# Prefetch of batch 1's natural-layout context and reordering of vector, scalar and pool work where phase C hands over to phase D

A Trainium2 kernel in raw Bass, reviewed for correctness before it was run.

## The reference

~~~python
import numpy as np
import jax
import jax.numpy as jnp
def _softmax(x, axis=-1):
    return jax.nn.softmax(x, axis=axis)
def _gelu(x):
    return jax.nn.gelu(x, approximate=True)
def _silu(x):
    return jax.nn.silu(x)
def _sigmoid(x):
    return jax.nn.sigmoid(x)
def _layernorm(x, axis=-1, eps=1e-05):
    m = jnp.mean(x, axis=axis, keepdims=True)
    v = jnp.var(x, axis=axis, keepdims=True)
    return (x - m) / jnp.sqrt(v + eps)
def _scatter_add(tgt, idx, src, axis=0):
    return tgt.at[idx].add(src)
def _segment_sum(src, seg, n):
    return jax.ops.segment_sum(src, seg, n)
kernel_name = 'mk_flamingo_gated_d2_seqx_r4_b92ee8'
def setup_inputs(seed: int=0):
    np.random.seed(seed)
    _w = jnp.asarray
    def _rec_inputs():
        import jax
        import jax.numpy as jnp
        _rk = jax.random.key(seed)
        x = -0.0005207 + 1.001 * jax.random.normal(jax.random.fold_in(_rk, 1), (16, 112, 1024), jnp.float32)
        _lenS = 112 - jax.random.randint(jax.random.fold_in(_rk, 7), (16,), 0, max(1, 112 // 4) + 1, jnp.int32)
        _lenS2 = 375 - jax.random.randint(jax.random.fold_in(_rk, 8), (16,), 0, max(1, 375 // 4) + 1, jnp.int32)
        _ctx_4096P = jax.random.normal(jax.random.fold_in(_rk, 11), (16, 16, 1024), jnp.float32)
        _ctx_4096c = jax.random.dirichlet(jax.random.fold_in(_rk, 511), 0.3 * jnp.ones((16,), jnp.float32), (16, 375))
        _ctx_4096t = jnp.einsum('bsk,bkd->bsd', _ctx_4096c, _ctx_4096P)
        _ctx_4096t = _ctx_4096t * jax.lax.rsqrt(jnp.mean(jnp.square(_ctx_4096t)) + 1e-12) * 0.953939
        ctx_4096 = -0.00010331 + 0.999899 * (_ctx_4096t + 0.3 * jax.random.normal(jax.random.fold_in(_rk, 611), (16, 375, 1024), jnp.float32))
        _g = jax.random.normal(jax.random.fold_in(_rk, 9001), (2, 2), jnp.float32)
        _g = jnp.sign(_g) * jnp.maximum(jnp.abs(_g), 1.0) + (_g == 0) * 1.0
        g_xattn = _g[0]
        g_ffn = _g[1]
        return (x, ctx_4096, g_xattn, g_ffn)
    x, ctx_4096, g_xattn, g_ffn = _rec_inputs()
    def _L0_xattn_setup():
        import jax, jax.numpy as jnp
        import numpy as np
        B, Q, D = (8, 64, 1024)
        CTX = 1024
        H, KV, HD = (16, 4, 96)
        G = H // KV
        key = jax.random.key(seed)
        ks = jax.random.split(key, 6)
        s = 0.02
        return {'latents': jax.random.normal(ks[0], (B, Q, D), jnp.float32), 'context': jax.random.normal(ks[1], (B, CTX, D), jnp.float32), 'Wq': jax.random.normal(ks[2], (H * HD, D), jnp.float32) * s, 'Wk': jax.random.normal(ks[3], (KV * HD, D), jnp.float32) * s, 'Wv': jax.random.normal(ks[4], (KV * HD, D), jnp.float32) * s, 'Wo': jax.random.normal(ks[5], (D, H * HD), jnp.float32) * s}
    _L0_xattn_all = _L0_xattn_setup()
    _L0_xattn_in = {k: v for k, v in _L0_xattn_all.items() if k in ('Wq', 'Wk', 'Wv', 'Wo')}
    del _L0_xattn_all
    def _L0_ffn_setup():
        import jax, jax.numpy as jnp
        import numpy as np
        BLOCK_SIZE = 16
        FP4_VALUES = jnp.array([0.0, 0.5, 1.0, 1.5, 2.0, 3.0, 4.0, 6.0, -0.0, -0.5, -1.0, -1.5, -2.0, -3.0, -4.0, -6.0], dtype=jnp.float32)
        def dequantize_nvfp4_sim(weight_q, weight_scales, block_size=BLOCK_SIZE):
            O, I = weight_q.shape
            vals = FP4_VALUES[weight_q]
            w = vals.reshape(O, I // block_size, block_size) * weight_scales[:, :, None]
            return w.reshape(O, I)
        key = jax.random.key(seed)
        k1, k2, k3 = jax.random.split(key, 3)
        O, I = (1024, 1024)
        x = jax.random.normal(k1, (2, 256, I), dtype=jnp.float32)
        weight_scales = jax.random.uniform(k2, (O, I // BLOCK_SIZE), dtype=jnp.float32, minval=0.01, maxval=1.0)
        weight_q = jax.random.randint(k3, (O, I), 0, 16, dtype=jnp.int32)
        return {'x': x, 'weight_scales': weight_scales, 'weight_q': weight_q}
    _L0_ffn_all = _L0_ffn_setup()
    _L0_ffn_in = {k: v for k, v in _L0_ffn_all.items() if k in ('weight_scales', 'weight_q')}
    del _L0_ffn_all
    def _L1_xattn_setup():
        import jax, jax.numpy as jnp
        import numpy as np
        TEXT_DIM = 1024
        FEATURE_DIM = 1024
        def _xavier_uniform(key, shape):
            fan_in, fan_out = (shape[1], shape[0])
            limit = float(np.sqrt(6.0 / (fan_in + fan_out)))
            return jax.random.uniform(key, shape, jnp.float32, -limit, limit)
        key = jax.random.key(seed)
        k1, k2, k3, k4 = jax.random.split(key, 4)
        text = jax.random.normal(k1, (8, 512, TEXT_DIM), jnp.float32)
        features = jax.random.normal(k2, (8, 144, FEATURE_DIM), jnp.float32)
        Wq = _xavier_uniform(k3, (FEATURE_DIM, TEXT_DIM))
        bq = jnp.zeros((FEATURE_DIM,), jnp.float32)
        Wk = _xavier_uniform(k4, (FEATURE_DIM, FEATURE_DIM))
        bk = jnp.zeros((FEATURE_DIM,), jnp.float32)
        return {'text': text, 'features': features, 'Wq': Wq, 'bq': bq, 'Wk': Wk, 'bk': bk}
    _L1_xattn_all = _L1_xattn_setup()
    _L1_xattn_in = {k: v for k, v in _L1_xattn_all.items() if k in ('Wq', 'bq', 'Wk', 'bk')}
    del _L1_xattn_all
    def _L1_ffn_setup():
        import jax, jax.numpy as jnp
        import numpy as np
        RANKS = (8, 16, 32, 64)
        TOPK = 1
        SCALING = 1.0 / 4
        key = jax.random.key(seed)
        ks = jax.random.split(key, 7)
        D_IN, D_OUT, MAX_R, N_RANKS = (1024, 1024, 64, len(RANKS))
        B_, S_ = (4, 512)
        return {'hidden_states': jax.random.normal(ks[0], (B_, S_, D_IN), jnp.float32), 'W': jax.random.normal(ks[1], (D_OUT, D_IN), jnp.float32) * 0.02, 'b': jax.random.normal(ks[2], (D_OUT,), jnp.float32) * 0.02, 'A': jax.random.normal(ks[3], (MAX_R, D_IN), jnp.float32) * 0.02, 'B': jnp.zeros((D_OUT, MAX_R), jnp.float32) + jax.random.normal(ks[4], (D_OUT, MAX_R), jnp.float32) * 0.02, 'gate_w': jax.random.normal(ks[5], (N_RANKS, D_IN), jnp.float32) * 0.02, 'gate_b': jax.random.normal(ks[6], (N_RANKS,), jnp.float32) * 0.02}
    _L1_ffn_all = _L1_ffn_setup()
    _L1_ffn_in = {k: v for k, v in _L1_ffn_all.items() if k in ('W', 'b', 'A', 'B', 'gate_w', 'gate_b')}
    del _L1_ffn_all
    return {'x': x, 'ctx_4096': ctx_4096, 'g_xattn': g_xattn, 'g_ffn': g_ffn, 'L0_xattn_Wq': _L0_xattn_in['Wq'], 'L0_xattn_Wk': _L0_xattn_in['Wk'], 'L0_xattn_Wv': _L0_xattn_in['Wv'], 'L0_xattn_Wo': _L0_xattn_in['Wo'], 'L0_ffn_weight_scales': _L0_ffn_in['weight_scales'], 'L0_ffn_weight_q': _L0_ffn_in['weight_q'], 'L1_xattn_Wq': _L1_xattn_in['Wq'], 'L1_xattn_bq': _L1_xattn_in['bq'], 'L1_xattn_Wk': _L1_xattn_in['Wk'], 'L1_xattn_bk': _L1_xattn_in['bk'], 'L1_ffn_W': _L1_ffn_in['W'], 'L1_ffn_b': _L1_ffn_in['b'], 'L1_ffn_A': _L1_ffn_in['A'], 'L1_ffn_B': _L1_ffn_in['B'], 'L1_ffn_gate_w': _L1_ffn_in['gate_w'], 'L1_ffn_gate_b': _L1_ffn_in['gate_b']}
def reference(x, ctx_4096, g_xattn, g_ffn, L0_xattn_Wq, L0_xattn_Wk, L0_xattn_Wv, L0_xattn_Wo, L0_ffn_weight_scales, L0_ffn_weight_q, L1_xattn_Wq, L1_xattn_bq, L1_xattn_Wk, L1_xattn_bk, L1_ffn_W, L1_ffn_b, L1_ffn_A, L1_ffn_B, L1_ffn_gate_w, L1_ffn_gate_b):
    import jax
    import jax.numpy as jnp
    def _L0_xattn_ref(latents, context, Wq, Wk, Wv, Wo):
        import jax, jax.numpy as jnp
        import numpy as np
        B, Q, D = (8, 64, 1024)
        CTX = 1024
        H, KV, HD = (16, 4, 96)
        G = H // KV
        b, q_len, _ = latents.shape
        hidden = jnp.concatenate([context, latents], axis=1)
        s_len = hidden.shape[1]
        q = (latents @ Wq.T).reshape(b, q_len, H, HD)
        k = (hidden @ Wk.T).reshape(b, s_len, KV, HD)
        v = (hidden @ Wv.T).reshape(b, s_len, KV, HD)
        q = q.transpose(0, 2, 1, 3).reshape(b, KV, G, q_len, HD)
        k = k.transpose(0, 2, 1, 3)
        v = v.transpose(0, 2, 1, 3)
        scale = 1.0 / jnp.sqrt(jnp.asarray(HD, q.dtype))
        scores = jnp.einsum('bkgqd,bksd->bkgqs', q, k) * scale
        attn = jax.nn.softmax(scores.astype(jnp.float32), axis=-1).astype(q.dtype)
        out = jnp.einsum('bkgqs,bksd->bkgqd', attn, v)
        out = out.reshape(b, H, q_len, HD).transpose(0, 2, 1, 3).reshape(b, q_len, H * HD)
        return out @ Wo.T
    def _L0_ffn_ref(x, weight_scales, weight_q):
        import jax, jax.numpy as jnp
        import numpy as np
        BLOCK_SIZE = 16
        FP4_VALUES = jnp.array([0.0, 0.5, 1.0, 1.5, 2.0, 3.0, 4.0, 6.0, -0.0, -0.5, -1.0, -1.5, -2.0, -3.0, -4.0, -6.0], dtype=jnp.float32)
        def dequantize_nvfp4_sim(weight_q, weight_scales, block_size=BLOCK_SIZE):
            O, I = weight_q.shape
            vals = FP4_VALUES[weight_q]
            w = vals.reshape(O, I // block_size, block_size) * weight_scales[:, :, None]
            return w.reshape(O, I)
        w = dequantize_nvfp4_sim(weight_q, weight_scales).astype(jnp.bfloat16)
        x_bf16 = x.astype(jnp.bfloat16)
        out = jnp.einsum('bsi,oi->bso', x_bf16, w)
        return out.astype(x.dtype)
    def _L1_xattn_ref(text, features, Wq, bq, Wk, bk):
        import jax, jax.numpy as jnp
        import numpy as np
        TEXT_DIM = 1024
        FEATURE_DIM = 1024
        def _xavier_uniform(key, shape):
            fan_in, fan_out = (shape[1], shape[0])
            limit = float(np.sqrt(6.0 / (fan_in + fan_out)))
            return jax.random.uniform(key, shape, jnp.float32, -limit, limit)
        Q = jnp.einsum('btx,dx->btd', text, Wq) + bq
        K = jnp.einsum('bpx,dx->bpd', features, Wk) + bk
        scale = 1.0 / jnp.sqrt(jnp.asarray(K.shape[-1], K.dtype))
        scores = jnp.einsum('btd,bpd->btp', Q, K) * scale
        attn = jax.nn.softmax(scores, axis=-1)
        attended = jnp.einsum('btp,bpd->btd', attn, features)
        return attended
    def _L1_ffn_ref(hidden_states, W, b, A, B, gate_w, gate_b):
        import jax, jax.numpy as jnp
        import numpy as np
        RANKS = (8, 16, 32, 64)
        TOPK = 1
        SCALING = 1.0 / 4
        bsz, seq, d_in = hidden_states.shape
        out = jnp.einsum('bsd,od->bso', hidden_states, W) + b
        x = hidden_states.reshape(-1, d_in)
        scores = x @ gate_w.T + gate_b
        probs = jax.nn.softmax(scores, axis=-1)
        routing_weights, selected = jax.lax.top_k(probs, TOPK)
        routing_weights = routing_weights / jnp.sum(routing_weights, axis=-1, keepdims=True)
        lora_outputs = jnp.stack([x @ A[:r, :].T @ B[:, :r].T for r in RANKS], axis=1)
        sel = jnp.take_along_axis(lora_outputs, selected[:, :, None], axis=1)
        final = jnp.sum(sel * routing_weights[:, :, None], axis=1)
        return out + final.reshape(bsz, seq, -1)
    x = x + jnp.tanh(g_xattn[0]) * _L0_xattn_ref(_layernorm(x, axis=-1), ctx_4096, L0_xattn_Wq, L0_xattn_Wk, L0_xattn_Wv, L0_xattn_Wo)
    x = x + jnp.tanh(g_ffn[0]) * _L0_ffn_ref(_layernorm(x, axis=-1), L0_ffn_weight_scales, L0_ffn_weight_q)
    x = x + jnp.tanh(g_xattn[1]) * _L1_xattn_ref(_layernorm(x, axis=-1), ctx_4096, L1_xattn_Wq, L1_xattn_bq, L1_xattn_Wk, L1_xattn_bk)
    x = x + jnp.tanh(g_ffn[1]) * _L1_ffn_ref(_layernorm(x, axis=-1), L1_ffn_W, L1_ffn_b, L1_ffn_A, L1_ffn_B, L1_ffn_gate_w, L1_ffn_gate_b)
    return x
_drawn_inputs = setup_inputs
def setup_inputs(seed=0):
    import zlib
    import numpy as np
    out = dict(_drawn_inputs(seed))
    spreads = {'g_ffn': (-1.0, 0.6), 'L1_xattn_bq': (0.0, 2.0), 'L1_xattn_bk': (0.0, 2.0)}
    factors = {'L1_xattn_Wq': 8.0,
     'L1_xattn_Wk': 8.0,
     'L1_ffn_W': 4.385,
     'L1_ffn_b': 64.0,
     'L1_ffn_A': 8.0,
     'L1_ffn_B': 8.0,
     'L1_ffn_gate_w': 8.0,
     'L1_ffn_gate_b': 34.626}
    for name, (base, spread) in spreads.items():
        noise = np.random.default_rng([zlib.crc32(name.encode()), seed]).standard_normal(out[name].shape)
        drawn = base * np.exp(spread * noise) if base else spread * noise
        out[name] = jnp.asarray(drawn.astype(out[name].dtype))
    for name, factor in factors.items():
        out[name] = (out[name] * factor).astype(out[name].dtype)
    return out
~~~

## The kernel before

This version passed the check below.

Parts that the change does not touch are left out, as marked.

~~~python
from contextlib import ExitStack
import concourse.bass as bass
from concourse import mybir
F32 = mybir.dt.float32
F16 = mybir.dt.float16
BF16 = mybir.dt.bfloat16
I32 = mybir.dt.int32
ALU = mybir.AluOpType
ACT = mybir.ActivationFunctionType
AX = mybir.AxisListType
P = 128
B, Q, D = 16, 112, 1024
S = 375
R = B * Q
TILES = R // P
KD = D // P
H, KV, HD = 16, 4, 96
G = H // KV
QW, KW = H * HD, KV * HD
WA = QW + 2 * KW
KO = QW // P
KO_EARLY = 8
SA = S + Q
STEPS = 16
SPLIT_AT = 7
LR = 64
NG = 4
RANKS = (8, 16, 32, 64)
CH = [(0, 128), (128, 128), (256, 119)]
HALF = 512
RING = 4
EPS = 1e-5
WS = 64.0
MS = 16.0
PASSES = ((0, 0), (0, 1), (1, 0))
# ... lines 36 to 51 left out
def layernorm(sb, sem, name, neg_half):
# ... lines 53 to 61 left out
    def measure(dve, x, n, t):
# ... lines 63 to 67 left out
        dve.wait_ge(aggr_done, t + 1)
        dve.tensor_scalar(var_eps[0:n, :], mean_var[0:n, 1:2], EPS, None, ALU.add).then_inc(var_ready, 1)
    def root(pool, n, t):
        pool.wait_ge(var_ready, t + 1)
# ... lines 72 to 76 left out
def build(nc, x, ctx_nat, ctx_t, gates, wa, wo, q4, sc4, wq1, wk1, bq1, bk1, w1, b1, wag, wb, gate_b, out):
    qk_s = nc.dram_tensor("qk_scratch", [2, HD, H + KV, R], F16).ap()
    v_s = nc.dram_tensor("v_scratch", [R, 2, KW], F16).ap()
    o_s = nc.dram_tensor("o_scratch", [2, QW, R], F16).ap()
    t_s = nc.dram_tensor("t_scratch", [2, P, KD, R], F16).ap()
    x2_s = nc.dram_tensor("x2_scratch", [R, D + 4], F32).ap()
    w4_s = nc.dram_tensor("w4_scratch", [P, KD * D], BF16).ap()
    with ExitStack() as whole:
        def alloc(scope):
            def sb(name, shape, dt):
                return scope.enter_context(nc.sbuf_tensor(name, shape, dt))
            def pb(name, shape, dt):
                return scope.enter_context(nc.psum_tensor(name, shape, dt))
            return sb, pb
        used = []
        def sem(name):
            used.append(nc.alloc_semaphore(name=name))
            return used[-1]
        def retire_semaphores():
            for s in used:
                nc.gpsimd.sem_clear(s)
                nc.release_semaphore(s)
# ... lines 99 to 108 left out
        with ExitStack() as mid:
# ... lines 110 to 115 left out
            with ExitStack() as aw:
# ... lines 117 to 121 left out
                def early_sem(name):
                    early.append(nc.alloc_semaphore(name=name))
# ... lines 124 to 127 left out
                with ExitStack() as st:
# ... lines 129 to 140 left out
                    BANKS = 8
# ... lines 142 to 152 left out
                    MAIN, LAST = slice(0, HD), slice(HD, P)
# ... lines 154 to 181 left out
                    M_PIECES, EARLY_PIECES = 2 * KD, 16
                    PER_ROW = (len(pieces) - M_PIECES - EARLY_PIECES) // (2 * KD - BANKS)
# ... lines 184 to 212 left out
                    def _(act):
# ... lines 214 to 216 left out
                        act.wait_ge(small_loaded, 48)
                        act.activation(tg[:, :], gate_in[:, :], ACT.Tanh).then_inc(tanh_ready, 1)
                        def high(n):
                            act.wait_ge(loaded[n % RING], 16 * (n // RING + 1))
# ... lines 221 to 241 left out
                    def _(dve):
# ... lines 243 to 263 left out
                        dve.wait_ge(tanh_ready, 1)
                        dve.tensor_scalar(tg_wo[:, :], tg[:, 0:1], 1.0 / WS, None, ALU.mult).then_inc(tanh_scaled, 1)
                        dve.tensor_scalar(tg_w1[:, :], tg[:, 3:4], 1.0 / WS, None, ALU.mult).then_inc(tanh_scaled, 1)
                        for n in range(M_PIECES, M_PIECES + EARLY_PIECES):
                            low(n)
# ... lines 269 to 335 left out
                ctx_raw = whole.enter_context(nc.sbuf_tensor("ctx_raw", [P, KD, S], F32, side="right"))
                cT = whole.enter_context(nc.sbuf_tensor("cT", [P, 2, 2, KD, S + 1], F16, side="right"))
                qk_stored = [nc.alloc_semaphore(name=f"a_qk_stored{i}") for i in range(3)]
                v_stored = [nc.alloc_semaphore(name=f"a_v_stored{i}") for i in range(2)]
                w4_stored = [nc.alloc_semaphore(name=f"a_w4_stored{i}") for i in range(2)]
                raw_loaded = nc.alloc_semaphore(name="b_raw_loaded")
                split_hi, split_lo = nc.alloc_semaphore(name="b_split_hi"), nc.alloc_semaphore(name="b_split_lo")
# ... lines 343 to 355 left out
                GT = 2
                GROUPS = TILES // GT
                TRIPLES = (H + KV) // G
                BLOCKS = GT + (G - 1) * TRIPLES
                PR, HB = 4, 3
                W4N = 2 * KD
                DEQ_PARTS = 6
                TURNS_AT = (5, 10)
                SPLIT_GROUP = GROUPS - 2
                with ExitStack() as st:
# ... lines 366 to 451 left out
                    def a_scalar(act):
# ... lines 453 to 457 left out
                        for n in range(GROUPS * BLOCKS):
# ... lines 459 to 462 left out
                            elif (c - GT) % (G - 1) == 0:
                                T = TRIPLES * g + (c - GT) // (G - 1)
# ... lines 465 to 550 left out
            wo_early = whole.enter_context(nc.sbuf_tensor("wo_early", [P, 2, KO_EARLY, D], F16, side="right"))
            wkv_flat = wkv_p.rearrange("p l k c -> p (l k c)")
            WO_LATE = 2 * (KO - KO_EARLY) * D
# ... lines 554 to 568 left out
            with ExitStack() as st:
# ... lines 570 to 601 left out
                WO_SPLIT = [2 * n + 1 for n in range(KO_EARLY)] + [2 * KO_EARLY + 1 + 3 * n for n in range(KO - KO_EARLY)]
                WO_LOAD = [0, 1] + [at + 1 for at in WO_SPLIT[:-2]]
# ... lines 604 to 606 left out
                KEYS = [(Q + a, n) for a, n in CH] + [(0, Q)]
                BLOCK = 3 * KD
                READ_AT = (2, 4, 6, 9, 12, 15)
                TOP_AT = 7
                TURN_AT = 13
                OUT_AT = STEPS - KO // 2
                FIRST_VALUES = (2, 5, 7)
# ... lines 614 to 788 left out
                def b_vector(dve):
                    a_vector(dve)
                    def block_low(p, b, k):
# ... lines 792 to 798 left out
                        else:
                            n = CH[k - 3][1]
                            dve.scalar_tensor_tensor(out=vv[0:n, p, k - 3, 1, :, 0:HD],
                                                     in0=kv_ps[0:n, k % 2, 0:KW].rearrange("s (g d) -> s g d", g=KV),
# ... lines 803 to 835 left out
                    def slot(j, p, b):
                        for i in range(STEPS):
# ... lines 838 to 841 left out
                            if i % 4 == 1:
                                if i >= 5:
                                    out_scaled(b, i // 4 - 1)
                                elif inside(b - 1, B):
                                    out_scaled(b - 1, 3)
                            if wo_chunk(WO_SPLIT, b, i) is not None:
                                wo_low(wo_chunk(WO_SPLIT, b, i))
                    run_slots(dve, slot, B)
                    out_scaled(B - 1, 3)
                def b_tensor(pe):
                    a_tensor(pe)
                    def project(p, b, m):
# ... lines 854 to 863 left out
                        else:
                            a, n = CH[k - 3]
                            last = mm(kv_ps[0:n, k % 2, 0:KW], cT[:, p, u, d, a:a + n], wkv_p[:, w, d, KW:2 * KW],
                                      start=(r == 0), stop=(r == BLOCK - 1))
# ... lines 868 to 886 left out
                    def scores(j, p, b, i):
# ... lines 888 to 896 left out
                        wait(pe, exped, 2 * (n - 1))
                        for x, (u, w) in enumerate(PASSES):
                            e = HD + 1 if x == 0 else HD
                            last = mm(s_ps[0:m, i % 2, 0:G * Q], kT[0:e, p, w, g, a:a + m],
                                      qT[0:e, p, u, g * G:(g + 1) * G, :], start=(x == 0), stop=(x == 2))
                        last.then_inc(scored, 1)
                    def attend(j, p, b, i):
# ... lines 904 to 910 left out
                        pe.wait_ge(p_lo, STEPS * b + i + 1)
                        for x, (u, w) in enumerate(PASSES):
                            e = HD if w else P
                            last = mm(o_ps[0:e, g % 2, 0:G * Q], vv[0:n, p, c, w, g, 0:e], pT[0:n, c, u, :],
                                      start=(c == 0 and x == 0), stop=(c == 3 and x == 2))
                        last.then_inc(pv, 1)
                    def first_out(k):
# ... lines 918 to 920 left out
                        pe.wait_ge(wo_lo, k + 1)
                        for n, (a, b) in enumerate(PASSES):
                            last = mm(x_ps[:, 0, :], oT[0][:, a, k, :], wo_part(b, k)[:, 0:HALF],
                                      start=(n == 0 and k == 0), stop=(n == 2 and k == KO - 1))
# ... lines 925 to 962 left out
            def kept(name, shape, dt):
                return whole.enter_context(nc.sbuf_tensor(name, shape, dt, side="right"))
# ... lines 965 to 973 left out
            w_hi_1, w_lo_1 = sem("d_w_hi"), sem("d_w_lo")
            wag_loaded, wb_loaded, bias_loaded = sem("d_wag_loaded"), sem("d_wb_loaded"), sem("d_bias_loaded")
            wag_hi, wb_hi, small_ready = sem("d_wag_hi"), sem("d_wb_hi"), sem("d_small_ready")
            cn_hi, cn_lo = sem("d_cn_hi"), sem("d_cn_lo")
            tx_loaded = [sem(f"d_tx_loaded{i}") for i in range(2)]
            STAGED = [("n", c) for c in range(3)] + [("w", k) for k in range(6)] + [("b", 0), ("w", 6), ("w", 7)]
            b_in = staged[:, STAGED.index(("b", 0)) % 3, :]
            def load_staged(sp, kind, i):
                n = STAGED.index((kind, i))
                if n >= 3:
                    old, at = STAGED[n - 3]
                    sp.wait_ge(w_lo_1 if old == "w" else cn_lo, at + 1)
                if kind == "w":
                    sp.dma_start(staged[:, n % 3, :], w1[:, i, :]).then_inc(staged_loaded[n % 3], 16)
# ... lines 988 to 990 left out
                else:
                    a, m = CH[i]
                    sp.dma_start(staged[0:m, n % 3, :], ctx_nat[0:1, a:a + m, :].rearrange("b s d -> (b s) d")
                                 ).then_inc(staged_loaded[n % 3], 16)
            def staged_high(act, kind, i):
# ... lines 996 to 999 left out
                else:
                    m = CH[i][1]
                    act.activation(cn[0:m, 0, i, :], staged[0:m, n % 3, :], ACT.Copy).then_inc(cn_hi, 1)
            def weight_low(dve, k):
                dve.wait_ge(w_hi_1, k + 1)
                dve.scalar_tensor_tensor(out=w1_part(1, k), in0=staged[:, STAGED.index(("w", k)) % 3, :], scalar=WS,
                                         in1=w1_part(0, k), op0=ALU.mult, op1=ALU.subtract).then_inc(w_lo_1, 1)
            def first_natural_low(dve, c):
                m = CH[c][1]
                dve.wait_ge(cn_hi, c + 1)
                dve.tensor_tensor(cn[0:m, 1, c, :], staged[0:m, STAGED.index(("n", c)) % 3, :], cn[0:m, 0, c, :],
                                  ALU.subtract).then_inc(cn_lo, 1)
            with ExitStack() as st:
                sb, pb = alloc(st)
# ... lines 1014 to 1043 left out
                KO_FIRST, KO_AHEAD = 10, 8
                SLOTS = TILES + 2
# ... lines 1046 to 1051 left out
                def c_sync(sp):
# ... lines 1053 to 1068 left out
                    def slot(j, p, s):
# ... lines 1070 to 1091 left out
                        if isinstance(s, int) and s == TILES:
                            sp.wait_ge(t_stored, 64)
                            for part in range(2):
                                sp.dma_start(rowsT[1][:, part, :, :], t_s[part, :, :, Q:2 * Q]).then_inc(tx_loaded[1], 16)
                            sp.wait_ge(x2_stored[0], 16 * (TILES // 2))
                            load_biases(sp)
                            store_turned(sp, s - 2)
                            load_staged(sp, "b", 0)
                            for k in range(6, KD):
                                load_staged(sp, "w", k)
                        if isinstance(s, int) and s == SLOTS - 1:
                            load_second(sp)
                            store_turned(sp, s - 2)
                    run_slots(sp, slot, SLOTS, 4)
                def c_gpsimd(pool):
                    b_gpsimd(pool)
                    def turned_low(s):
                        pool.wait_ge(tT_hi, s - 1)
                        pool.tensor_tensor(tT[:, 1, :], t32[:, :], tT[:, 0, :], ALU.subtract).then_inc(tT_lo, 1)
                    def slot(j, p, s):
                        if inside(s - 2, TILES) and not (isinstance(s, int) and s == TILES):
                            turned_low(s)
                        if inside(s - 1, TILES):
                            norm2_root(pool, P, s - 1)
                        if inside(s, TILES):
# ... lines 1117 to 1171 left out
                def c_vector(dve):
# ... lines 1173 to 1180 left out
                    def slot(j, p, s):
                        if inside(s, TILES):
                            residual1(j, p, s, 0)
                        if inside(s - 1, TILES):
                            t = s - 1
                            if isinstance(s, int) and s == TILES:
                                for k in range(3):
                                    weight_low(dve, k)
                            if inside(t - 2, TILES):
                                dve.wait_ge(x2_stored[1 - p], 16 * (j - 1 + p))
                            for h in range(2):
                                cols = slice(h * HALF, (h + 1) * HALF)
                                dve.wait_ge(f_read, 2 * t + h + 1)
                                dve.scalar_tensor_tensor(out=x2[:, 1 - p, cols], in0=f_b[:, h, :], scalar=tg[:, 1:2],
                                                         in1=x1[:, 1 - p, cols], op0=ALU.mult, op1=ALU.add
                                                         ).then_inc(x2_ready, 1)
# ... lines 1197 to 1202 left out
                        if inside(s - 1, TILES):
# ... lines 1204 to 1206 left out
                            dve.wait_ge(dotted, s)
                            dve.tensor_scalar(x2[:, 1 - p, D:D + 1], qb[:, :], s0[:, 0:1], None,
                                              ALU.add).then_inc(qb_ready, 1)
                        if inside(s - 1, TILES):
# ... lines 1211 to 1221 left out
                                first_natural_low(dve, c)
                            dve.wait_ge(wag_hi, 1)
                            dve.scalar_tensor_tensor(out=wag_p[:, 1, :, :], in0=ag_in[:, :, :], scalar=WS, in1=wag_p[:, 0, :, :],
                                                     op0=ALU.mult, op1=ALU.subtract).then_inc(small_ready, 1)
                        if isinstance(s, int) and s == TILES:
                            softmax_tail(dve, 0)
                            for k in range(3, 5):
                                weight_low(dve, k)
                        if inside(s - 1, TILES):
                            wait(dve, tT_lo, s - 1)
                            for h in range(2):
                                if isinstance(s, int) and s == TILES and h == 1:
                                    attention_added(dve, 0, 0)
                                cols = slice(h * HALF, (h + 1) * HALF)
                                dve.wait_ge(t_done, 2 * (s - 1) + h + 1)
                                chunks = slice(h * KD // 2, (h + 1) * KD // 2)
                                dve.scalar_tensor_tensor(out=t32[:, cols].rearrange("p (k r) -> p k r", r=P),
                                                         in0=t_ps[:, h, :].rearrange("p (k r) -> p k r", r=P), scalar=1.0 / MS,
                                                         in1=c_col[:, chunks, :].to_broadcast([P, KD // 2, P]),
                                                         op0=ALU.mult, op1=ALU.add
                                                         ).then_inc(t32_ready, 1)
                        if isinstance(s, int) and s == TILES:
                            weight_low(dve, 5)
                            dve.wait_ge(wb_hi, 1)
                            dve.scalar_tensor_tensor(out=wb_p[:, 1, :], in0=b_in[:, :], scalar=WS, in1=wb_p[:, 0, :],
                                                     op0=ALU.mult, op1=ALU.subtract).then_inc(small_ready, 1)
                            for k in range(6, KD):
                                weight_low(dve, k)
                    run_slots(dve, slot, SLOTS, 4)
                def c_tensor(pe):
                    b_tensor(pe)
                    def out_proj(j, p, t, h, first=0, end=KO):
                        if h == 0 and first == 0:
                            pe.wait_ge(o_loaded[p], 32 * (j + 1))
                        if first == 0:
                            wait(pe, x1_ready, 2 * (t - 1) + h + 1)
                        for k in range(first, end):
                            for n, (a, b) in enumerate(PASSES):
                                last = mm(x_ps[:, h, :], oT[p][:, a, k, :], wo_part(b, k)[:, h * HALF:(h + 1) * HALF],
                                          start=(n == 0 and k == 0), stop=(n == 2 and k == KO - 1))
# ... lines 1262 to 1267 left out
                    def slot(j, p, s):
# ... lines 1269 to 1300 left out
                        if inside(s - 1, TILES):
                            pe.wait_ge(y2T_hi, s)
                            for h in range(2):
                                wait(pe, t32_ready, 2 * (s - 2) + h + 1)
                                for m in range(h * KD // 2, (h + 1) * KD // 2):
                                    if isinstance(s, int) and s == TILES and m == KD // 2:
                                        probs_turned(pe, 0)
                                    if isinstance(s, int) and s == TILES and m == KD // 2 + 1:
                                        attend1(pe, 0)
                                    for n, (a, b) in enumerate(PASSES):
                                        if m == 0 and n == 2:
                                            pe.wait_ge(y2T_lo, s)
# ... lines 1313 to 1318 left out
        AG = LR + NG
        with ExitStack() as st:
            sb, pb = alloc(st)
            cn_raw = sb("d_cn_raw", [P, 3, D], F32)
            res = sb("d_res", [Q, 2, D], F32)
            rows2 = [x2_first, sb("d_x2", [Q, D + 4], F32)]
# ... lines 1325 to 1338 left out
            gate_bias = sb("d_gate_bias", [P, NG], F32)
            tg_b = sb("d_tg_b", [P, D], F32)
            s1_ps = pb("d_s_ps", [P, HALF], F32)
            a_ps = pb("d_a_ps", [P, 2, HALF], F32)
# ... lines 1343 to 1345 left out
            y3_ps = tr1[:, :, 0:KD * Q].bitcast(F32).rearrange("p h (k r) -> p h k r", r=Q)
            cn_loaded = sem("d_cn_loaded")
            scored1, maxed, biased, exped1 = sem("d_scored"), sem("d_maxed"), sem("d_biased"), sem("d_exped")
            shifted = sem("d_shifted")
            inverted, normed, p1_hi, p1_lo = sem("d_inverted"), sem("d_normed"), sem("d_p_hi"), sem("d_p_lo")
            ptr, pT_ready = sem("d_ptr"), sem("d_pT_ready")
            attended, x3_ready, x3b_ready = sem("d_attended"), sem("d_x3_ready"), sem("d_x3b_ready")
            y3_ready = sem("d_y3_ready")
            y3tr, y3T_hi, y3T_lo = sem("d_y3tr"), sem("d_y3T_hi"), sem("d_y3T_lo")
            ag_done, gate, gate_exp = sem("d_ag_done"), sem("d_gate"), sem("d_gate_exp")
# ... lines 1356 to 1358 left out
            norm3_measure, norm3_root, norm3_scaled = layernorm(sb, sem, "d_norm", neg_half)
            tg_b_ready, second_loaded = sem("d_tg_b_ready"), sem("d_second_loaded")
            SCALE = D ** -0.5
            GATE_STEPS = 9
            def softmax_head(dve, j, p, s):
# ... lines 1364 to 1369 left out
                dve.wait_ge(maxed, s + 1)
                dve.tensor_scalar(sm[:, 1:2], sm[:, 0:1], rows2[p][:, D:D + 1], None, ALU.add).then_inc(shifted, 1)
                dve.wait_ge(shifted, s + 1)
                dve.tensor_scalar(sm[:, 2:3], rows2[p][:, D:D + 1], sm[:, 1:2], SCALE, ALU.subtract,
                                  ALU.mult).then_inc(biased, 1)
            def softmax_tail(dve, s):
# ... lines 1376 to 1378 left out
                wait(dve, p1_lo, s)
                dve.tensor_scalar(pn[:, 0:S], ex1[:, 0:S], sm[:, 4:5], None, ALU.mult).then_inc(normed, 1)
                dve.wait_ge(normed, s + 1)
                wait(dve, ptr, s)
                dve.tensor_copy(pp[:, 0, 0:S], pn[:, 0:S]).then_inc(p1_hi, 1)
            def attention_added(dve, p, s):
                for h in range(2):
                    cols = slice(h * HALF, (h + 1) * HALF)
                    dve.wait_ge(attended, 2 * s + h + 1)
                    dve.scalar_tensor_tensor(out=x3[:, cols], in0=a_ps[0:Q, h, :], scalar=tg[0:Q, 2:3],
                                             in1=rows2[p][:, cols], op0=ALU.mult, op1=ALU.add
                                             ).then_inc(x3_ready, 1)
                dve.wait_ge(x3_ready, 2 * s + 2)
                norm3_measure(dve, x3[:, :], Q, s)
                wait(dve, y3tr, s)
                norm3_scaled(dve, y3[:, :], x3[:, :], Q, s).then_inc(y3_ready, 1)
            def bias_added(dve, p, s):
                dve.tensor_tensor(x3b[:, p, :], x3[:, :], tg_b[0:Q, :], ALU.add).then_inc(x3b_ready, 1)
            def prob_trailing(pool, s):
                pool.wait_ge(p1_hi, s + 1)
# ... lines 1399 to 1405 left out
            def probs_read(act, s):
                act.wait_ge(ptr, s + 1)
                for c, (a, n) in enumerate(CH):
                    for part in range(2):
                        o = (part * 3 + c) * Q
# ... lines 1411 to 1424 left out
            def probs_turned(pe, s):
                for part in range(2):
                    pe.wait_ge((p1_hi, p1_lo)[part], s + 1)
                    for c, (a, n) in enumerate(CH):
                        o = (part * 3 + c) * Q
                        last = pe.transpose(tr1[0:n, 0, o:o + Q], pp[:, part, a:a + n], ident[0:Q, 0:Q])
                last.then_inc(ptr, 1)
            def attend1(pe, s):
                pe.wait_ge(cn_lo, 3 * (s + 1))
                pe.wait_ge(pT_ready, 6 * (s + 1))
                for h in range(2):
                    wait(pe, x3_ready, 2 * (s - 1) + h + 1)
                    for i, (a, b) in enumerate(PASSES):
                        for c, (_, n) in enumerate(CH):
                            last = mm(a_ps[0:Q, h, :], pT1[0:n, a, c, :],
                                      cn[0:n, b, c, h * HALF:(h + 1) * HALF],
                                      start=(i == 0 and c == 0), stop=(i == 2 and c == 2))
                    last.then_inc(attended, 1)
            def later(s):
                return inside(s, B) and not (isinstance(s, int) and s == 0)
            def rows_in(j, p):
                return 48 * (j + 1) - (16 if p == 1 else 0)
            def load_biases(sp):
                sp.dma_start(tg_b[:, :], b1.to_broadcast([P, D])).then_inc(bias_loaded, 16)
                sp.dma_start(gate_bias[:, :], gate_b.to_broadcast([P, NG])).then_inc(bias_loaded, 16)
            def load_second(sp):
                sp.wait_ge(t_done, 2 * TILES)
                sp.dma_start(rows2[1][:, 0:D + 1], x2_s[Q:2 * Q, 0:D + 1]).then_inc(second_loaded, 16)
            block = st.enter_context(nc.Block())
            @block.sync
            def _(sp):
                def load_natural(b):
                    wait(sp, cn_lo, 3 * b)
                    for c, (a, n) in enumerate(CH):
                        sp.dma_start(cn_raw[0:n, c, :], ctx_nat[bass.ds(b, 1), a:a + n, :].rearrange(
                            "b s d -> (b s) d")).then_inc(cn_loaded, 16)
                def load_rows(p, b):
                    wait(sp, x3_ready, 2 * (b - 1))
                    for part in range(2):
                        sp.dma_start(rowsT[p][:, part, :, :], t_s[part, :, :, rows(b, Q)]).then_inc(tx_loaded[p], 16)
                    sp.dma_start(rows2[p][:, 0:D + 1], x2_s[rows(b, Q), 0:D + 1]).then_inc(tx_loaded[p], 16)
                c_sync(sp)
                def slot(j, p, s):
                    if inside(s + 1, B):
                        if later(s):
                            load_raw(sp, s + 1 + B, s + 1)
                            if isinstance(s, int) and s == 1:
                                for i in range(2):
                                    sp.wait_ge(x2_stored[i], 16 * (TILES // 2))
                                sp.wait_ge(t_stored, 32 * TILES)
                            load_rows(1 - p, s + 1)
                        load_natural(s + 1)
                    if inside(s - 1, B):
                        sp.wait_ge(res_ready, 2 * s)
                        sp.dma_start(out[rows(s - 1, Q), :], res[:, 1 - p, :]).then_inc(stored[1 - p], 16)
                run_slots(sp, slot, B + 2, 4)
                for i in range(2):
                    sp.wait_ge(stored[i], 16 * (B // 2))
            @block.gpsimd
            def _(pool):
                c_gpsimd(pool)
                def natural_low(b):
                    for c, (a, n) in enumerate(CH):
                        pool.wait_ge(cn_hi, 3 * b + c + 1)
                        pool.tensor_tensor(cn[0:n, 1, c, :], cn_raw[0:n, c, :], cn[0:n, 0, c, :], ALU.subtract
                                           ).then_inc(cn_lo, 1)
                def slot(j, p, s):
                    if later(s):
                        prob_trailing(pool, s)
                    if later(s) and inside(s + 1, B):
                        for k in range(KD):
                            split_low(pool, 1 - p, s + 1 + B, k)
                    if later(s):
                        norm3_root(pool, Q, s)
                    if inside(s + 1, B):
                        wait(pool, y3_ready, s + 1)
                        natural_low(s + 1)
                run_slots(pool, slot, B + 2, 4)
            @block.scalar
            def _(act):
                c_scalar(act)
                def natural_high(b):
                    act.wait_ge(cn_loaded, 48 * b)
                    wait(act, attended, 2 * b)
                    for c, (a, n) in enumerate(CH):
                        act.activation(cn[0:n, 0, c, :], cn_raw[0:n, c, :], ACT.Copy).then_inc(cn_hi, 1)
                def slot(j, p, s):
                    if inside(s - 1, B):
                        act.wait_ge(y3tr, s)
                        act.activation(y3T[:, 0, :, :].rearrange("p (h k) r -> p h k r", h=2), y3_ps,
                                       ACT.Copy).then_inc(y3T_hi, 1)
                    if later(s):
                        exponent(act, s)
                    if inside(s - 1, B):
                        act.wait_ge(gate, GATE_STEPS * (s - 1) + 3)
                        act.activation(gp[:, :], gs[:, :], ACT.Exp, accum_out=sm[:, 12:13]).then_inc(gate_exp, 1)
                    if later(s):
                        probs_read(act, s)
                    if inside(s - 1, B):
                        act.wait_ge(ltr, s)
                        act.activation(lowT[:, :, :], tr1[:, 1, 0:2 * Q].rearrange("p (l r) -> p l r", l=2),
                                       ACT.Copy).then_inc(lowT_ready, 1)
                    if later(s) and inside(s + 1, B):
                        act.wait_ge(scored1, s)
                        for k in range(KD):
                            split_high(act, 1 - p, s + 1 + B, k)
                    if inside(s + 1, B):
                        natural_high(s + 1)
                run_slots(act, slot, B + 2, 4)
            @block.vector
            def _(dve):
                c_vector(dve)
                dve.wait_ge(t_done, 2 * TILES)
                dve.memset(low_p[:, :, :].rearrange("q l c -> q (l c)"), 0.0).then_inc(small_ready, 1)
                def gate_head(t):
                    base = GATE_STEPS * t
                    dve.wait_ge(ag_done, t + 1)
                    dve.scalar_tensor_tensor(out=gs[:, :], in0=ag_ps[0:Q, LR:AG], scalar=1.0 / WS,
                                             in1=gate_bias[0:Q, :], op0=ALU.mult, op1=ALU.add).then_inc(gate, 1)
                    dve.wait_ge(gate, base + 1)
                    dve.tensor_reduce(sm[:, 5:6], gs[:, :], AX.X, ALU.max).then_inc(gate, 1)
                    dve.wait_ge(gate, base + 2)
                    dve.tensor_scalar(gs[:, :], gs[:, :], sm[:, 5:6], None, ALU.subtract).then_inc(gate, 1)
                def gate_tail(t):
                    base = GATE_STEPS * t
                    dve.wait_ge(gate_exp, t + 1)
                    dve.reciprocal(sm[:, 13:14], sm[:, 12:13]).then_inc(gate, 1)
                    dve.wait_ge(gate, base + 4)
                    dve.tensor_scalar(gp[:, :], gp[:, :], sm[:, 13:14], None, ALU.mult).then_inc(gate, 1)
                    dve.wait_ge(gate, base + 5)
                    dve.tensor_tensor_scan(sm[:, 8:12], gp[:, :], gp[:, :], 0.0, ALU.max, ALU.max).then_inc(gate, 1)
                    dve.wait_ge(gate, base + 6)
                    dve.reciprocal(sm[:, 14:15], sm[:, 11:12]).then_inc(gate, 1)
                    dve.tensor_scalar(sm[:, 16:19], sm[:, 8:11], sm[:, 11:12], None, ALU.is_lt).then_inc(gate, 1)
                    dve.wait_ge(gate, base + 8)
                    dve.tensor_scalar(sm[:, 15:16], sm[:, 11:12], sm[:, 14:15], 1.0 / WS, ALU.mult,
                                      ALU.mult).then_inc(gate, 1)
                    dve.wait_ge(gate, base + 9)
                    wait(dve, low_lo, t)
                    dve.tensor_scalar(low[:, 0:RANKS[0]], ag_ps[0:Q, 0:RANKS[0]], sm[:, 15:16], None,
                                      ALU.mult).then_inc(low_hi, 1)
                    for i in range(3):
# ... lines 1567 to 1569 left out
                    dve.wait_ge(low_hi, 6 * t + 4)
                    wait(dve, ltr, t)
                    dve.tensor_copy(low_p[:, 0, 0:LR], low[:, :]).then_inc(low_hi, 1)
                    dve.tensor_copy(low_p[:, 1, LR:2 * LR], low[:, :]).then_inc(low_hi, 1)
                    dve.wait_ge(low_hi, 6 * t + 6)
                    dve.tensor_tensor(low_p[:, 0, LR:2 * LR], low[:, :], low_p[:, 0, 0:LR], ALU.subtract).then_inc(low_lo, 1)
                def slot(j, p, s):
                    if inside(s - 1, B):
                        dve.wait_ge(y3T_hi, s)
                        dve.tensor_tensor(y3T[:, 1, :, :].rearrange("p (h k) r -> p h k r", h=2), y3_ps,
                                          y3T[:, 0, :, :].rearrange("p (h k) r -> p h k r", h=2), ALU.subtract
                                          ).then_inc(y3T_lo, 1)
                    if isinstance(s, int) and s == 1:
                        dve.wait_ge(bias_loaded, 32)
                        dve.tensor_scalar(tg_b[:, :], tg_b[:, :], tg[:, 3:4], None, ALU.mult).then_inc(tg_b_ready, 1)
                        dve.wait_ge(tg_b_ready, 1)
                        bias_added(dve, 0, 0)
                    if later(s):
                        softmax_head(dve, j, p, s)
                    if inside(s - 1, B):
                        gate_head(s - 1)
                    if later(s):
                        softmax_tail(dve, s)
                    if inside(s - 1, B):
                        gate_tail(s - 1)
                    if later(s):
                        attention_added(dve, p, s)
                        bias_added(dve, p, s)
                    if inside(s - 1, B):
                        if inside(s - 3, B):
                            dve.wait_ge(stored[1 - p], 16 * (j - 1 + p))
                        dve.wait_ge(x3b_ready, s)
                        for h in range(2):
                            cols = slice(h * HALF, (h + 1) * HALF)
                            dve.wait_ge(ffn_done, 2 * (s - 1) + h + 1)
                            dve.scalar_tensor_tensor(out=res[:, 1 - p, cols], in0=f1_ps[0:Q, h, :],
                                                     scalar=tg_w1[0:Q, :], in1=x3b[:, 1 - p, cols],
                                                     op0=ALU.mult, op1=ALU.add).then_inc(res_ready, 1)
                run_slots(dve, slot, B + 2, 4)
            @block.tensor
            def _(pe):
# ... lines 1611 to 1629 left out
                def slot(j, p, s):
                    if later(s):
                        scores_begun(pe, j, p, s)
                    if inside(s - 1, B):
                        pe.wait_ge(y3_ready, s)
                        if inside(s - 2, B):
                            pe.wait_ge(lowT_ready, s - 1)
# ... lines 1637 to 1639 left out
                        last.then_inc(y3tr, 1)
                    if later(s):
                        scores_ended(pe, p)
                    if inside(s - 1, B):
                        pe.wait_ge(y3T_hi, s)
                        wait(pe, low_lo, s - 1)
                        if isinstance(s, int) and s == 1:
                            pe.wait_ge(t32_ready, 2 * TILES)
                            pe.wait_ge(small_ready, 3)
                        for n, (a, b) in enumerate(PASSES):
                            if n == 2:
                                pe.wait_ge(y3T_lo, s)
# ... lines 1652 to 1655 left out
                        ffn(s - 1, 0, (0, 1))
                    if later(s):
                        probs_turned(pe, s)
                    if inside(s - 1, B):
# ... lines 1660 to 1664 left out
                        last.then_inc(ltr, 1)
                    if later(s):
                        attend1(pe, s)
                    if inside(s - 1, B):
# ... lines 1669 to 1674 left out
def kernel(**inputs):
# ... lines 1676 to 1680 left out
    arrays = {
        "x": i["x"].reshape(R, D),
        "ctx_nat": ctx,
        "ctx_t": ctx.reshape(B, S, KD, P).transpose(0, 3, 2, 1),
        "gates": np.stack([i["g_xattn"][0], i["g_ffn"][0], i["g_xattn"][1], i["g_ffn"][1]]).reshape(1, 4),
# ... lines 1686 to 1701 left out
    args = [nc.dram_tensor(k, v.shape, mybir.dt.from_np(v.dtype), kind="ExternalInput").ap()
            for k, v in arrays.items()]
    out = nc.dram_tensor("out_rows", [R, D], F32, kind="ExternalOutput").ap()
# ... lines 1705 to 1708 left out
~~~

## The change

The change shortens the handover from the tile phase to the per-batch phase. The raw context rows of batch 1 are requested in the last slot of `c_sync`, before the final turned tile is stored. Their high and low splits move into slot 1 of the scalar and pool programs, just before `attend1(pe, 1)` needs them. On the vector engine `weight_low(dve, 5)` fills the wait for the first attention product, and the bias work for batch 0 moves behind the gate work.

~~~diff
--- before.py
+++ after.py
@@ -1100,8 +1100,9 @@
                             for k in range(6, KD):
                                 load_staged(sp, "w", k)
                         if isinstance(s, int) and s == SLOTS - 1:
                             load_second(sp)
+                            load_natural(sp, 1)
                             store_turned(sp, s - 2)
                     run_slots(sp, slot, SLOTS, 4)
                 def c_gpsimd(pool):
                     b_gpsimd(pool)
@@ -1230,8 +1231,9 @@
                         if inside(s - 1, TILES):
                             wait(dve, tT_lo, s - 1)
                             for h in range(2):
                                 if isinstance(s, int) and s == TILES and h == 1:
+                                    weight_low(dve, 5)
                                     attention_added(dve, 0, 0)
                                 cols = slice(h * HALF, (h + 1) * HALF)
                                 dve.wait_ge(t_done, 2 * (s - 1) + h + 1)
                                 chunks = slice(h * KD // 2, (h + 1) * KD // 2)
@@ -1240,9 +1242,8 @@
                                                          in1=c_col[:, chunks, :].to_broadcast([P, KD // 2, P]),
                                                          op0=ALU.mult, op1=ALU.add
                                                          ).then_inc(t32_ready, 1)
                         if isinstance(s, int) and s == TILES:
-                            weight_low(dve, 5)
                             dve.wait_ge(wb_hi, 1)
                             dve.scalar_tensor_tensor(out=wb_p[:, 1, :], in0=b_in[:, :], scalar=WS, in1=wb_p[:, 0, :],
                                                      op0=ALU.mult, op1=ALU.subtract).then_inc(small_ready, 1)
                             for k in range(6, KD):
@@ -1449,16 +1450,16 @@
                 sp.dma_start(gate_bias[:, :], gate_b.to_broadcast([P, NG])).then_inc(bias_loaded, 16)
             def load_second(sp):
                 sp.wait_ge(t_done, 2 * TILES)
                 sp.dma_start(rows2[1][:, 0:D + 1], x2_s[Q:2 * Q, 0:D + 1]).then_inc(second_loaded, 16)
+            def load_natural(sp, b):
+                wait(sp, cn_lo, 3 * b)
+                for c, (a, n) in enumerate(CH):
+                    sp.dma_start(cn_raw[0:n, c, :], ctx_nat[bass.ds(b, 1), a:a + n, :].rearrange(
+                        "b s d -> (b s) d")).then_inc(cn_loaded, 16)
             block = st.enter_context(nc.Block())
             @block.sync
             def _(sp):
-                def load_natural(b):
-                    wait(sp, cn_lo, 3 * b)
-                    for c, (a, n) in enumerate(CH):
-                        sp.dma_start(cn_raw[0:n, c, :], ctx_nat[bass.ds(b, 1), a:a + n, :].rearrange(
-                            "b s d -> (b s) d")).then_inc(cn_loaded, 16)
                 def load_rows(p, b):
                     wait(sp, x3_ready, 2 * (b - 1))
                     for part in range(2):
                         sp.dma_start(rowsT[p][:, part, :, :], t_s[part, :, :, rows(b, Q)]).then_inc(tx_loaded[p], 16)
@@ -1472,9 +1473,9 @@
                                 for i in range(2):
                                     sp.wait_ge(x2_stored[i], 16 * (TILES // 2))
                                 sp.wait_ge(t_stored, 32 * TILES)
                             load_rows(1 - p, s + 1)
-                        load_natural(s + 1)
+                            load_natural(sp, s + 1)
                     if inside(s - 1, B):
                         sp.wait_ge(res_ready, 2 * s)
                         sp.dma_start(out[rows(s - 1, Q), :], res[:, 1 - p, :]).then_inc(stored[1 - p], 16)
                 run_slots(sp, slot, B + 2, 4)
@@ -1488,17 +1489,19 @@
                         pool.wait_ge(cn_hi, 3 * b + c + 1)
                         pool.tensor_tensor(cn[0:n, 1, c, :], cn_raw[0:n, c, :], cn[0:n, 0, c, :], ALU.subtract
                                            ).then_inc(cn_lo, 1)
                 def slot(j, p, s):
+                    if isinstance(s, int) and s == 1:
+                        natural_low(1)
                     if later(s):
                         prob_trailing(pool, s)
                     if later(s) and inside(s + 1, B):
                         for k in range(KD):
                             split_low(pool, 1 - p, s + 1 + B, k)
                     if later(s):
                         norm3_root(pool, Q, s)
-                    if inside(s + 1, B):
-                        wait(pool, y3_ready, s + 1)
+                    if later(s) and inside(s + 1, B):
+                        pool.wait_ge(y3_ready, s + 1)
                         natural_low(s + 1)
                 run_slots(pool, slot, B + 2, 4)
             @block.scalar
             def _(act):
@@ -1517,8 +1520,10 @@
                         exponent(act, s)
                     if inside(s - 1, B):
                         act.wait_ge(gate, GATE_STEPS * (s - 1) + 3)
                         act.activation(gp[:, :], gs[:, :], ACT.Exp, accum_out=sm[:, 12:13]).then_inc(gate_exp, 1)
+                    if isinstance(s, int) and s == 1:
+                        natural_high(1)
                     if later(s):
                         probs_read(act, s)
                     if inside(s - 1, B):
                         act.wait_ge(ltr, s)
@@ -1527,9 +1532,9 @@
                     if later(s) and inside(s + 1, B):
                         act.wait_ge(scored1, s)
                         for k in range(KD):
                             split_high(act, 1 - p, s + 1 + B, k)
-                    if inside(s + 1, B):
+                    if later(s) and inside(s + 1, B):
                         natural_high(s + 1)
                 run_slots(act, slot, B + 2, 4)
             @block.vector
             def _(dve):
@@ -1578,21 +1583,21 @@
                         dve.wait_ge(y3T_hi, s)
                         dve.tensor_tensor(y3T[:, 1, :, :].rearrange("p (h k) r -> p h k r", h=2), y3_ps,
                                           y3T[:, 0, :, :].rearrange("p (h k) r -> p h k r", h=2), ALU.subtract
                                           ).then_inc(y3T_lo, 1)
-                    if isinstance(s, int) and s == 1:
-                        dve.wait_ge(bias_loaded, 32)
-                        dve.tensor_scalar(tg_b[:, :], tg_b[:, :], tg[:, 3:4], None, ALU.mult).then_inc(tg_b_ready, 1)
-                        dve.wait_ge(tg_b_ready, 1)
-                        bias_added(dve, 0, 0)
                     if later(s):
                         softmax_head(dve, j, p, s)
                     if inside(s - 1, B):
                         gate_head(s - 1)
                     if later(s):
                         softmax_tail(dve, s)
                     if inside(s - 1, B):
                         gate_tail(s - 1)
+                    if isinstance(s, int) and s == 1:
+                        dve.wait_ge(bias_loaded, 32)
+                        dve.tensor_scalar(tg_b[:, :], tg_b[:, :], tg[:, 3:4], None, ALU.mult).then_inc(tg_b_ready, 1)
+                        dve.wait_ge(tg_b_ready, 1)
+                        bias_added(dve, 0, 0)
                     if later(s):
                         attention_added(dve, p, s)
                         bias_added(dve, p, s)
                     if inside(s - 1, B):
~~~

## The check

The check is the build for the chip, then a run in the instruction-level simulator with its race detector on. The run must end, and the outputs must be finite and agree with the reference within bounds. The ways it can end:

A. it passes
B. a data race: two accesses to the same memory (SBUF, PSUM or DRAM) that nothing orders, a PSUM bank conflict among them
C. a semaphore race: a wait that different increments can meet, or an increment or clear that is not ordered with a wait and can change what the wait sees
D. deadlock or hang: instructions wait on each other for ever, whether the build finds the cycle, the simulator stops, or the run times out
E. NaN or inf turns up in an output or on the way
F. wrong values: finite, but they differ from the reference by more than the check allows
G. a read of memory that was never written or still holds another tile's data, or an access out of bounds
H. the build refuses the kernel: no space, an operand or instruction that the hardware rules do not allow, or a check of the builder such as low-precision accumulation
I. the chip stops the program with an error

## The review, before the run

**`cn_raw`, loaded earlier.** This place deserves the least trust. `cn_raw` belongs to phase D's scope, so its 12 KiB lie over memory that earlier phases used.

- Before, `load_natural` followed `store_turned(sp, s - 2)`, which presumably waits for the last tile's `tT_lo`. Now only `load_second`'s `sp.wait_ge(t_done, 2 * TILES)` and a wait on `cn_lo` stand ahead of it.
- The accesses that lose their ordering include tile 13's last `t32` write with its `c_col` read, the `tT` high copy and the pool subtraction. A race needs `cn_raw` to overlap `t32`, `tT` or `c_col`.
- Phase D's scope opens after `mid` has closed. `cn_raw` is its first allocation, so it starts at the base of `mid`, while `t32` and `tT` probably sit above in phase C's inner scope.
- `mid` most likely holds large PE weights that die at `t_done` 28. `rows2[1]`, allocated at about 20 KiB, was already loaded under that same wait, which fits.
- The remaining doubt is a small `c_col` placed at the front of `mid`.

**`cn_raw` reuse.** `load_natural(sp, 2)` waits for `cn_lo` 6. That count follows all three pool reads, which follow the scalar reads through `cn_hi`. The call is now under `later(s)`, so batch 1 is loaded once, and `cn_loaded` still reaches 48 per batch.

**`cn`.** `natural_high(1)` waits for `attended` 2, so `attend1(pe, 0)` is finished before the overwrite. `natural_low(1)` waits for `cn_hi` 4 to 6, so the dropped `y3_ready` wait is not needed for this buffer. `attend1(pe, 1)` waits for `cn_lo` 6.

**Norm scratch without the `y3_ready` wait.** `norm3_root(pool, Q, 1)` waits for `var_ready` 2. The vector engine produces that after waiting for `y3T_hi` 1, which follows `y3tr` and `y3_ready` 1. The order survives.

**Cycles in slot 1.**
- Scalar runs `exponent(1)`, the gate exponential, `natural_high(1)`, then `probs_read(1)`.
- Pool's `natural_low(1)` blocks `prob_trailing(1)` until `natural_high(1)`.
- Besides its own waits for `cn_loaded` 48 and `attended` 2, `natural_high(1)` stands behind the gate exponential's wait for `gate` 3, from `gate_head(0)`. That needs `ag_done` and the scores, which PE issues before `probs_turned`.
- `probs_read(1)` needs `p1_lo` 2, but it follows `natural_high(1)`. No cycle.

**Sync order.** `cn_lo` 3 is already required by `attend1(pe, 0)`, which PE runs before `t_done` 28. Loading ahead of `store_turned` therefore cannot block the store.

**`weight_low(dve, 5)`.**
- It needs `w_hi_1` 6 before `attention_added(dve, 0, 0)`.
- The load of `("w", 5)` uses ring slot 8 % 3 = 2 and waits for `w_lo_1` 3, which the vector engine gives at the start of slot `TILES`.
- `("w", 7)` is entry 11 and still waits for `w_lo_1` 6.
- A deadlock needs the scalar engine to convert `("w", 5)` after the high copy of tile 13, which waits for `t32_ready` 28. That copy appears to belong to the following slot, but the scalar body is not shown.
- The destination `w1_part(1, 5)` is now written before `t_done` 28. Its storage must outlive phase C and so should not be in the matrix PE still reads.

**`bias_added(dve, 0, 0)`.** It now directly precedes `attention_added(dve, 1, 1)`, which overwrites `x3`.
- This is a write after a read on one engine, in program order. The Trainium skill's "VectorE: DVE Perf Modes" page warns of same-engine read-after-write, which is a different case.
- The `x3b_ready` counts keep their order, 1 then 2, and the result step still waits for `x3b_ready`.

**Semaphores.** `cn_lo` takes vector increments 1 to 3, then pool increments. The pool ones need `attended` 2, which follows PE's wait for `cn_lo` 3, so the groups cannot mix.

**Build and numerics.** No allocation, shape or arithmetic changes. `load_natural` is a local of `build`, defined before `c_sync` is called. The `s == 1` test is already used by sync, vector and PE with the same slot count.

Chances: A 70, B 14, C 2, D 9, E 1, F 1, G 1, H 1, I 1.

Forecast: A

## The result

The version failed with a data race.

~~~text
RaceCondition: Single-core race (core 0)
WRITE(d_x3) without proper synchronization with prior op READ(d_x3) which is DVE instruction #1496, but this WRITE is only synchronized with DVE instructions through #1495.
Prior Instruction I-6938 : DVE TensorTensor wait:S[d_tg_b_ready]>=1 out=[dt.float32@d_x3b_set:[[2048, 112], [1, 1024]]] in=[dt.float32@d_x3_set:[[1024, 112], [1, 1024]], dt.float32@d_tg_b_set:[[1024, 112], [1, 1024]]] op=AluOpType.add  update:S[d_x3b_ready]++1
Current Instruction I-6940 : DVE TensorScalarPtr wait:S[d_attended]>=3 out=[dt.float32@d_x3_set:[[1024, 112], [1, 512]]] in=[dt.float32@d_a_ps_set:[[1024, 112], [1, 512]], dt.float32@tg_set+2:[[4, 112], [1, 1]], dt.float32@d_x2_set:[[1028, 112], [1, 512]]] op0=AluOpType.mult reverse0=False op1=AluOpType.add reverse1=False apply_transpose=False is_tensor_scalar_addr=False is_scalar_tensor_tensor=True is_tensor_tensor_scan=False negate_second_output=False  update:S[d_x3_ready]++1
~~~

## The repair

A later version passed the same check. Against the failing version:

~~~diff
--- before.py
+++ after.py
@@ -1591,18 +1591,19 @@
                     if later(s):
                         softmax_tail(dve, s)
                     if inside(s - 1, B):
                         gate_tail(s - 1)
                     if isinstance(s, int) and s == 1:
                         dve.wait_ge(bias_loaded, 32)
                         dve.tensor_scalar(tg_b[:, :], tg_b[:, :], tg[:, 3:4], None, ALU.mult).then_inc(tg_b_ready, 1)
                         dve.wait_ge(tg_b_ready, 1)
                         bias_added(dve, 0, 0)
+                        dve.wait_ge(x3b_ready, 1)
                     if later(s):
                         attention_added(dve, p, s)
                         bias_added(dve, p, s)
                     if inside(s - 1, B):
                         if inside(s - 3, B):
                             dve.wait_ge(stored[1 - p], 16 * (j - 1 + p))
                         dve.wait_ge(x3b_ready, s)
                         for h in range(2):
                             cols = slice(h * HALF, (h + 1) * HALF)
~~~

## Why

**The fault.** In slot 1 of the vector program the change moves the bias block from ahead of `softmax_head` to just after `gate_tail(s - 1)`. The order becomes:

- `dve.tensor_scalar(tg_b[:, :], ...).then_inc(tg_b_ready, 1)`
- `dve.wait_ge(tg_b_ready, 1)`
- `bias_added(dve, 0, 0)`, which reads `x3` of batch 0 and writes `x3b[:, 0, :]`
- `attention_added(dve, 1, 1)`, which writes `x3` of batch 1

There is one `x3`, not one per parity. The last two steps therefore form a write after a read of the same bytes on the vector engine.

The tool's two instructions are these two steps. The prior one is the `TensorTensor` that waits for `d_tg_b_ready` and increments `d_x3b_ready`. The current one waits for `d_attended` >= 3. That is `2 * s + h + 1` with s = 1 and h = 0, so it is the first half of batch 1.

The detector does not accept queue order on the vector engine for these two instructions. It asks for a waited-for completion, or an explicit drain, that covers the read.

- The nearest wait on a vector increment is `tg_b_ready`. Its producer stands directly before the read, which fits "through #1495" with the read as #1496.
- The other wait is `attended` >= 3, given by PE in `attend1(pe, 1)`. PE's vector-side dependencies there, such as `p1_hi` from `softmax_tail`, come before the bias block. Nothing PE waits for comes from the bias addition.

**Why the version before passed.** The same read came near the start of the slot, behind only the `y3T` subtraction and the `tg_b` `tensor_scalar`, and `softmax_head(dve, j, p, s)` followed it. That routine issues a vector instruction with `.then_inc(shifted, 1)` and then runs `dve.wait_ge(shifted, s + 1)`. The tool counts a wait as covering every vector instruction up to the one waited for, so this wait also covered the earlier read. The gate and softmax-tail waits covered it again. These waits were written for other data and ordered `x3` incidentally. The move put the read behind all of them.

**Why only slot 1.** In later trips `bias_added(dve, p, s)` stands near the end of one slot, with the result step behind it, and the next `attention_added` comes a slot later. The `shifted` and other vector self-waits stand between them.

**The repair.** The one added line is `dve.wait_ge(x3b_ready, 1)` after `bias_added(dve, 0, 0)`. `x3b_ready` is incremented by the instruction that reads `x3`, and only batch 0's call has run by then. Value 1 therefore means exactly that this read has completed. The write of batch 1 is then ordered behind it.

This is a real completion wait on the right instruction, so it cures the missing order rather than hiding it. It adds no deadlock, because its producer stands directly ahead of it on the same queue.

The repair has no other line, and the version with it passed. The early `load_natural`, the split moves in scalar and pool, and the earlier `weight_low(dve, 5)` therefore did not cause the failure. The check accepts them as they stand.

## On a chip

Nothing shown settles whether a chip would give wrong values here. The Trainium skill's page "VectorE: DVE Perf Modes" reports stale data for a same-engine read after write with no semaphore between, and it reports no measurement of a write after a read. The vector queue is strictly in order and the reading instruction is issued first, so harm looks unlikely, but that is an inference.

## The review in hindsight

The review reached the exact place and let it go: "This is a write after a read on one engine, in program order. The Trainium skill's "VectorE: DVE Perf Modes" page warns of same-engine read-after-write, which is a different case." It assumed that program order on one engine counts as order for the race detector when the hazard is a write after a read. A page that measures one hazard does not excuse the other, and the check includes a race detector.

The text of the change was enough to raise the doubt. No line between `bias_added(dve, 0, 0)` and the write to `x3` waits for the read to complete. The nearest waits are `tg_b_ready`, which stands ahead of the read and is given by the instruction before it, and `attended`, given by PE. In the old order `dve.wait_ge(shifted, s + 1)` stood between them, and the move removed it.

Letter B received 14, and the place the review trusted least was `cn_raw` over older memory. The later version, which leaves that load unchanged, passed, so that place was sound under the check. The conclusions on `weight_low(dve, 5)` and the slot 1 cycles were also borne out by that pass.

## What to carry to other kernels

When an instruction is moved along one engine's queue, list the self-waits that used to stand between it and the next access to its buffers, including waits written for other data. They may have been its only ordering. This race detector wants a completion wait or an explicit drain for a write after a read on the vector engine too, and a wait on the producer just before the read does not cover the read itself. Check that some wait ahead of the write covers the reading instruction itself, for example one on the semaphore it increments, at a count that cannot be reached without that increment.
